# A change to a kernel

A Trainium2 kernel in raw Bass. Each change is traced through the code before it is run; then its result is given, and at the end why.

## The reference

~~~python
import numpy as np
import jax
import jax.numpy as jnp
def _softmax(x, axis=-1):
    return jax.nn.softmax(x, axis=axis)
def _gelu(x):
    return jax.nn.gelu(x, approximate=True)
def _silu(x):
    return jax.nn.silu(x)
def _sigmoid(x):
    return jax.nn.sigmoid(x)
def _layernorm(x, axis=-1, eps=1e-05):
    m = jnp.mean(x, axis=axis, keepdims=True)
    v = jnp.var(x, axis=axis, keepdims=True)
    return (x - m) / jnp.sqrt(v + eps)
def _scatter_add(tgt, idx, src, axis=0):
    return tgt.at[idx].add(src)
def _segment_sum(src, seg, n):
    return jax.ops.segment_sum(src, seg, n)
kernel_name = 'mk_gnn_resnorm_d2_gnn_r16_fe69d6'
def setup_inputs(seed: int=0):
    np.random.seed(seed)
    _w = jnp.asarray
    def _rec_inputs():
        import jax
        import jax.numpy as jnp
        _gk = jax.random.key(seed)
        x = -0.0004402 + 1 * jax.random.normal(jax.random.fold_in(_gk, 1), (6250, 16), jnp.float32)
        src = jax.random.randint(jax.random.fold_in(_gk, 2), (200000,), 0, 6250, jnp.int32)
        dst = jax.random.randint(jax.random.fold_in(_gk, 3), (200000,), 0, 6250, jnp.int32)
        _o = jnp.argsort(dst, stable=True)
        src = src[_o]
        dst = dst[_o]
        edge_attr_16 = -3.57403e-05 + 0.999761 * jax.random.normal(jax.random.fold_in(_gk, 12), (200000, 16), jnp.float32)
        return (x, src, dst, edge_attr_16)
    x, src, dst, edge_attr_16 = _rec_inputs()
    def _L0_gnn_setup():
        import jax, jax.numpy as jnp
        import numpy as np
        N_NODES = 1875
        N_EDGES = 18750
        IN_FEATS = 16
        OUT_FEATS = 16
        EDGE_DIM = 16
        key = jax.random.key(seed)
        ks = jax.random.split(key, 8)
        feat = jax.random.normal(ks[0], (N_NODES, IN_FEATS), dtype=jnp.float32)
        efeat = jax.random.normal(ks[1], (N_EDGES, EDGE_DIM), dtype=jnp.float32)
        W_msg = jax.random.normal(ks[2], (EDGE_DIM, IN_FEATS * OUT_FEATS), dtype=jnp.float32) * 0.1
        b_msg = jnp.zeros((IN_FEATS * OUT_FEATS,), dtype=jnp.float32)
        W_attn = jax.random.normal(ks[3], (EDGE_DIM, IN_FEATS * OUT_FEATS), dtype=jnp.float32) * 0.1
        b_attn = jnp.zeros((IN_FEATS * OUT_FEATS,), dtype=jnp.float32)
        src = jax.random.randint(ks[4], (N_EDGES,), 0, N_NODES, dtype=jnp.int32)
        dst = jax.random.randint(ks[5], (N_EDGES,), 0, N_NODES, dtype=jnp.int32)
        return {'feat': feat, 'efeat': efeat, 'W_msg': W_msg, 'b_msg': b_msg, 'W_attn': W_attn, 'b_attn': b_attn, 'src': src, 'dst': dst}
    _L0_gnn_all = _L0_gnn_setup()
    _L0_gnn_in = {k: v for k, v in _L0_gnn_all.items() if k in ('W_msg', 'b_msg', 'W_attn', 'b_attn')}
    del _L0_gnn_all
    def _L1_gnn_setup():
        import jax, jax.numpy as jnp
        import numpy as np
        N_NODES = 6250
        N_EDGES = 200000
        D_FEAT = 16
        key = jax.random.key(seed)
        k1, k2, k3 = jax.random.split(key, 3)
        x = jax.random.normal(k1, (N_NODES, D_FEAT), dtype=jnp.float32)
        edge_index = jax.random.randint(k2, (2, N_EDGES), 0, N_NODES, dtype=jnp.int64)
        edge_attr = jax.random.normal(k3, (N_EDGES, D_FEAT), dtype=jnp.float32)
        return {'x': x, 'edge_index': edge_index, 'edge_attr': edge_attr}
    _L1_gnn_all = _L1_gnn_setup()
    _L1_gnn_in = {k: v for k, v in _L1_gnn_all.items() if k in ()}
    del _L1_gnn_all
    return {'x': x, 'src': src, 'dst': dst, 'edge_attr_16': edge_attr_16, 'L0_gnn_W_msg': _L0_gnn_in['W_msg'], 'L0_gnn_b_msg': _L0_gnn_in['b_msg'], 'L0_gnn_W_attn': _L0_gnn_in['W_attn'], 'L0_gnn_b_attn': _L0_gnn_in['b_attn']}
def reference(x, src, dst, edge_attr_16, L0_gnn_W_msg, L0_gnn_b_msg, L0_gnn_W_attn, L0_gnn_b_attn):
    import jax
    import jax.numpy as jnp
    def _L0_gnn_ref(feat, efeat, W_msg, b_msg, W_attn, b_attn, src, dst):
        import jax, jax.numpy as jnp
        import numpy as np
        N_NODES = 1875
        N_EDGES = 18750
        IN_FEATS = 16
        OUT_FEATS = 16
        EDGE_DIM = 16
        N, in_f = feat.shape
        E = efeat.shape[0]
        w_m = (efeat @ W_msg + b_msg).reshape(E, in_f, -1)
        w_a = (efeat @ W_attn + b_attn).reshape(E, in_f, -1)
        h_src = feat[src][:, :, None]
        e1 = w_m * h_src
        e2 = w_a * h_src
        seg_max = jax.ops.segment_max(e2, dst, num_segments=N)
        ex = jnp.exp(e2 - seg_max[dst])
        denom = jax.ops.segment_sum(ex, dst, num_segments=N)
        attn = ex / denom[dst]
        ft = jax.ops.segment_sum(e1 * attn, dst, num_segments=N)
        return ft.sum(axis=1)
    def _L1_gnn_ref(x, edge_index, edge_attr):
        import jax, jax.numpy as jnp
        import numpy as np
        N_NODES = 6250
        N_EDGES = 200000
        D_FEAT = 16
        nb_node = x.shape[0]
        dst = edge_index[1]
        sums = jax.ops.segment_sum(edge_attr, dst, num_segments=nb_node)
        counts = jax.ops.segment_sum(jnp.ones((edge_attr.shape[0],), dtype=edge_attr.dtype), dst, num_segments=nb_node)
        denom = jnp.where(counts > 0, counts, jnp.ones_like(counts))
        return sums / denom[:, None]
    edge_index = jnp.stack([src, dst])
    x = _layernorm(x + _L0_gnn_ref(x, edge_attr_16, L0_gnn_W_msg, L0_gnn_b_msg, L0_gnn_W_attn, L0_gnn_b_attn, src, dst), axis=-1)
    x = _layernorm(x + _L1_gnn_ref(x, edge_index, edge_attr_16), axis=-1)
    return x
_drawn_inputs = setup_inputs
def setup_inputs(seed=0):
    import zlib
    import numpy as np
    out = dict(_drawn_inputs(seed))
    spreads = {'L0_gnn_b_msg': (0.0, 0.1), 'L0_gnn_b_attn': (0.0, 0.1)}
    factors = {}
    for name, (base, spread) in spreads.items():
        noise = np.random.default_rng([zlib.crc32(name.encode()), seed]).standard_normal(out[name].shape)
        drawn = base * np.exp(spread * noise) if base else spread * noise
        out[name] = jnp.asarray(drawn.astype(out[name].dtype))
    for name, factor in factors.items():
        out[name] = (out[name] * factor).astype(out[name].dtype)
    return out
~~~

## The kernel

This version passes the check below. Parts that the changes do not touch are left out, as marked.

~~~python
import concourse.bass as bass
from concourse import mybir
from contextlib import ExitStack
import math
N = 6250
E = 200000
L = 8
NC = 49
NP = 128 * NC
EB = 512
NB = 391
EC = 1563
# ... lines 13 to 17 left out
ARENA = 47878
RC = 240
NR = 128 * RC
RW = 64
# ... lines 22 to 24 left out
K = 100
# ... lines 26 to 41 left out
CAPS = [56, 45, 43, 41, 40, 40, 39, 38, 38, 37, 37, 36, 36, 36, 35, 35, 35, 34, 34, 34, 33, 33, 33, 32, 32, 32, 32, 31,
        31, 31, 30, 30, 30, 29, 29, 29, 28, 28, 28, 27, 27, 27, 26, 26, 25, 24, 24, 23, 21]
DEG = [c + c % 2 for c in CAPS]
BINS = 64
def sizes(d):
    return min((s for s in ([8] * e + [6] * f for e in range(9) for f in range(4)) if sum(s) == d), key=len)
GRP, FIRST, LAST = [], [], []
# ... lines 49 to 53 left out
NGR = len(GRP)
PAIR, FROM = [], []
# ... lines 56 to 83 left out
HMS = [g + 1 if GRP[g][0] == 0 else LAST[0] + 1 + GRP[g][0] for g in range(NGR)]
FINS = {USED[LAST[k]]: k for k in range(NC)}
NST = len(STEPS) + 4
def gnn_kernel(nc, xt, dst, src, ea, es, wc, cst, out):
    f32, bf16, i32 = mybir.dt.float32, mybir.dt.bfloat16, mybir.dt.int32
    ALU, ACT, AX = mybir.AluOpType, mybir.ActivationFunctionType, mybir.AxisListType
    RECD = nc.dram_tensor("rec_d", [EP, RW], i32, kind="Internal").ap()
    RTD = nc.dram_tensor("rt_d", [NR, 4], f32, kind="Internal").ap()
    NIDD = nc.dram_tensor("nid_d", [NR + 2], f32, kind="Internal").ap()
    E0D = nc.dram_tensor("e0_d", [NR], f32, kind="Internal").ap()
    CND = nc.dram_tensor("cn_d", [NR], f32, kind="Internal").ap()
    MKD = nc.dram_tensor("mk_d", [RC, MW], f32, kind="Internal").ap()
# ... lines 96 to 102 stand in the diff
        def sb(name, shape, dt=f32):
            return ctx.enter_context(nc.sbuf_tensor(name, shape, dt))
        def sem(name):
            return ctx.enter_context(nc.semaphore(name))
        AR = sb("AR", [128, ARENA])
        def arena(lowest=0):
            used = [lowest]
            def take(shape, dt=f32):
                size = math.prod(shape[1:])
                words = size // 2 if dt == bf16 else size
                lo = used[0]
                used[0] += words + words % 2
                assert used[0] <= ARENA, used[0]
                x = AR[0:shape[0], lo:lo + words]
                x = x if dt == f32 else x.bitcast(dt)
                dims = "abcd"[:len(shape) - 1]
                if len(shape) > 2:
                    x = x.rearrange(f"p ({' '.join(dims)}) -> p {' '.join(dims)}", **dict(zip(dims, shape[1:])))
                return x
            return take
        gen, reg = arena(), arena()
        prep = arena(ARENA - 32200)
        OH = prep([128, BINS, NC])
        CUM = prep([128, BINS, NC])
        KI = prep([128, NC], i32)
        KF = prep([128, NC])
        QFR = prep([128, NC])
# ... lines 130 to 136 stand in the diff
        FB = prep([128, NB])
        JK = prep([128, 512])
        WF = prep([17, 512])
        WD = prep([17, 512])
        FLW = prep([1, 512], bf16)
        WH = prep([17, 3, 512], bf16)
        WSQ = prep([17, 512])
        XL = prep([125, 800])
# ... lines 145 to 150 left out
        CS = sb("CS", [128, 884])
        IDN, TRI, E127 = CS[:, 0:128], CS[:, 128:256], CS[:, 256:257]
        NVAL, RID, IO8 = CS[:, 257:307], CS[:, 307:547], CS[:, 547:555]
        SENT, ONE = CS[0:1, 555:557], CS[0:1, 557:685]
        IOTA, CAPB = CS[:, 692:820], CS[:, 820:884]
        IDB = sb("IDB", [128, 128], bf16)
# ... lines 157 to 211 left out
        REC = gen([128, 4, L * RW])
        HM = gen([128, 2, L * 16])
        LT = sb("LT", [K, 3, L * 128], bf16)
# ... lines 215 to 238 left out
        FT, SA = (VALF[:, 16 * NC * k:16 * NC * k + 16 * NC].rearrange("p (c k) -> p c k", k=16) for k in range(2))
        XN = gen([128, NC, 16])
        Y = gen([128, NC, 16])
        Y2 = gen([128, NC, 16])
        ST = gen([128, 4, NC])
        RCN2 = gen([128, NC])
# ... lines 245 to 252 stand in the diff
        CM = reg([128, 2, NC])
        RRT = reg([128, 256])
        TPT = reg([128, 256])
# ... lines 256 to 277 stand in the diff
        PMB = PX[:, 0, :]
        PDN = PX[:, 1:3, :].rearrange("p b e -> p (b e)")
        PDR = PX[:, 2, :]
# ... lines 281 to 291 stand in the diff
        d_ro = [sem(f"d_ro{i}") for i in range(2)]
        d_bl = [sem(f"d_bl{i}") for i in range(8)]
        d_rec = [sem(f"d_rec{i}") for i in range(4)]
        d_mk = [sem(f"d_mk{i}") for i in range(3)]
        d_lt = [sem(f"d_lt{i}") for i in range(3)]
# ... lines 297 to 305 left out
        def fork(eng, regular, general):
            over = eng.alloc_register(f"over_{eng.engine.value}")
            eng.wait_ge(S["v_tot"], 1)
# ... lines 309 to 313 left out
        def hg_sem(g):
            return d_h[GRP[g][0] % 3][GRP[g][3]]
        def hg_count(g):
            k, j0, n, a = GRP[g]
            return 16 * sum(max(0, min(m, CAPS[x] - j)) for x, j, m, y in GRP[:g + 1] if x % 3 == k % 3 and y == a)
        def em(g, lo=0, hi=None):
            hi = GRP[g][2] if hi is None else hi
            return EMR[:, 512 * (AT[g] + lo):512 * (AT[g] + hi)]
        def feat(g, lo=0, hi=None):
# ... lines 323 to 330 stand in the diff
            sp.dma_start(CS[:, :], cst).then_inc(S["d_cs"], 16)
            sp.dma_start(FI[:, :], dst.rearrange("(b e) -> e b", e=EB)[0:1, :],
                         allow_slow_non_contiguous=True).then_inc(S["d_f"], 16)
            sp.dma_start(WF[:, :], wc).then_inc(S["d_w"], 16)
            sp.dma_start(XL[:, :], xt[0:N, :].rearrange("(p c) w -> p (c w)", p=125)).then_inc(S["d_x"], 16)
# ... lines 336 to 342 left out
            sp.wait_ge(S["v_w"], 2)
            sp.wait_ge(S["g_m"], 2)
            for k, part in enumerate((0, 0, 0, 1, 1, 2)):
                sp.dma_start(WS[16 * k:16 * k + 16, :], WH[0:16, part, :]).then_inc(S["d_w2"], 16)
            for k in range(3):
                sp.dma_start(WS[96 + k:97 + k, :], WH[16:17, k, :]).then_inc(S["d_w2"], 16)
            sp.dma_start(WS[99:100, :], FLW[:, :]).then_inc(S["d_w2"], 16)
            for q in range(2, NQE):
# ... lines 351 to 371 stand in the diff
                    sp.dma_start(out[p0 * NC:p1 * NC, :].rearrange("(p c) k -> p c k", c=NC), YB[p0:p1, :, :])\
                      .then_inc(S["d_out"], 16)
                sp.dma_start(out[127 * NC:N, :].unsqueeze(0), YB[127:128, 0:N - 127 * NC, :]).then_inc(S["d_out"], 16)
                sp.wait_ge(S["d_out"], 48)
            def general():
# ... lines 377 to 386 left out
                def record(q):
                    o, n = chunks[q]
                    sp.wait_ge(S["v_x3"], q + 1)
# ... lines 390 to 395 left out
                sp.wait_ge(S["g_b"], 8)
# ... lines 397 to 407 left out
                def mask(t):
# ... lines 409 to 411 left out
                    sp.dma_start(MK[:, t % 3, :], MKD[t:t + 1, :].broadcast_to([128, MW])).then_inc(d_mk[t % 3], 16)
                def copies(t):
                    if t >= 3:
                        sp.wait_ge(S["p_W"], 4 * (t - 3) + 4)
                    sp.dma_start(LT[99:100, t % 3, :], FLGD[t:t + 1, :]).then_inc(d_lt[t % 3], 16)
                    sp.wait_ge(S["a_T"], t + 1)
                    sp.dma_start(LT[48:80, t % 3, :], LT[0:32, t % 3, :]).then_inc(d_lt[t % 3], 16)
                    sp.dma_start(LT[80:96, t % 3, :], LT[0:16, t % 3, :]).then_inc(d_lt[t % 3], 16)
# ... lines 420 to 423 left out
                def masks(t, nt, pace):
# ... lines 425 to 431 left out
                    if t == 4:
                        sp.wait_ge(S["v_tr"], 12)
# ... lines 434 to 437 left out
                    if t == 6:
                        sp.wait_ge(S["d_fl"], 64)
                        for h in range(2):
                            for k in range(2):
                                sp.dma_start(FLG2[:, k, h, :], FLD[k:k + 1, :].broadcast_to([128, RC])).then_inc(S["d_fg"], 16)
                    if t == 8:
                        sp.dma_start(tiles[:, NS:RC, :], DI[:, :].unsqueeze(1).broadcast_to([128, RC - NS, DW])).then_inc(S["d_ini"], 16)
# ... lines 445 to 462 left out
                sp.dma_start(out[127 * NC:N, :].unsqueeze(0), Y2[127:128, 0:N - 127 * NC, :]).then_inc(S["d_out"], 16)
# ... lines 464 to 466 left out
        def _(g):
            g.memset(FLW[:, :], 0.0).then_inc(S["g_m"], 1)
            g.wait_ge(S["g_m"], 1)
            flv = FLW[:, :].rearrange("p (i a o) -> p i a o", a=2, o=16)
            g.memset(flv[:, :, 0, :], PADS).then_inc(S["g_m"], 1)
            g.memset(ONES[:, :], 1.0).then_inc(S["g_m"], 1)
            g.memset(LASTP[:, 0:1], 0.0).then_inc(S["g_m"], 1)
            g.wait_ge(S["g_m"], 4)
            g.memset(LT[96:99, :, :], 1.0).then_inc(S["g_m"], 1)
            g.wait_ge(S["g_m"], 5)
            g.memset(HGF[:, :], 0.0).then_inc(S["g_m"], 1)
            g.memset(NRM[:, :], 0.0).then_inc(S["g_m"], 1)
            dv = dst.rearrange("(b e) -> b e", e=EB)
            for c in range(50):
                g.wait_ge(S["v_q"], c // 5 + 1)
                if c >= 8:
                    g.wait_ge(S["v_blk"], c - 7)
                g.indirect_dma_start(BF[:, c % 8, :], None, dv,
                                     bass.IndirectOffsetOnAxis(ap=QI[:, c:c + 1], axis=0)).then_inc(d_bl[c % 8], 16)
            def regular():
                g.wait_ge(S["v_tab"], 1)
# ... lines 488 to 494 stand in the diff
                    g.indirect_dma_start(XE[:, lo:lo + 17 * DEG[k]], None, es,
                                         bass.IndirectOffsetOnAxis(ap=E0I[:, k:k + 1], axis=0)).then_inc(d_xe[k % 2], 16)
                def feats(k):
                    lo = 17 * roff[k % 2]
                    g.wait_ge(d_xe[k % 2], 16 * (k // 2 + 1))
                    if k >= 3:
                        g.wait_ge(S["v_mult"], FROM[LAST[k - 3] + 1])
                    for h in range(FIRST[k], LAST[k] + 1):
                        if h == FIRST[k] + 1 and k + 1 < NC:
                            runs_of(k + 1)
                        j0, n = GRP[h][1:3]
                        for j in range(j0, min(j0 + n, CAPS[k])):
                            g.indirect_dma_start(feat(h, j - j0, j - j0 + 1), None, xt,
                                                 bass.IndirectOffsetOnAxis(ap=XE[:, lo + 17 * j:lo + 17 * j + 1], axis=0))\
                             .then_inc(hg_sem(h), 16)
                def results(k):
                    g.wait_ge(S["a_out"], k + 1)
                    g.wait_ge(S["v_sa"], k + 1)
# ... lines 513 to 518 stand in the diff
                        results(k - 5)
                for k in range(NC - 5, NC):
                    results(k)
            def general():
                g.memset(M1[:, :], -1.0).then_inc(S["g_b"], 1)
                g.memset(DI[:, :], 0.0).then_inc(S["g_b"], 1)
                g.wait_ge(S["g_b"], 2)
                g.memset(DI[:, 0:256], 1.0).then_inc(S["g_b"], 1)
                g.memset(ZR[:, :], 0.0).then_inc(S["g_b"], 1)
                g.memset(CX[:, 0:1], -1.0).then_inc(S["g_b"], 1)
                g.memset(MC[:, :, :], 0.0).then_inc(S["g_b"], 1)
                g.memset(RSH[:, :, 0:1], 0.0).then_inc(S["g_b"], 1)
                g.memset(CSH[:, :, :, 0:1], 0.0).then_inc(S["g_b"], 1)
# ... lines 532 to 540 left out
                g.wait_ge(S["v_pc"], 1)
# ... lines 542 to 547 left out
                g.wait_ge(S["v_rr"], 3)
# ... lines 549 to 551 left out
                g.dma_start(NIDD[0:1].unsqueeze(0), SENT[:, 0:1]).then_inc(S["d_s1"], 16)
                g.dma_start(NIDD[NR + 1:NR + 2].unsqueeze(0), SENT[:, 1:2]).then_inc(S["d_s1"], 16)
# ... lines 554 to 560 left out
                g.wait_ge(S["v_tr"], 9)
                g.dma_start(MKD.rearrange("(h t) r -> t h r", h=2), MKT[:, :, :]).then_inc(S["d_mkd"], 16)
                g.wait_ge(S["v_rb"], 1)
                g.dma_start(FLGD.rearrange("(h t) (j r) -> t h j r", h=2, j=L), FLGT).then_inc(S["d_mkd"], 16)
                g.wait_ge(S["d_mkd"], 32)
                g.wait_ge(S["v_tr"], 18)
                def rows(t, cover):
# ... lines 568 to 570 left out
                    if t >= 4:
                        g.wait_ge(S["p_T"], t - 3)
                        g.wait_ge(S["v_hm"], t - 3)
                        g.wait_ge(S["v_ev"], t - 3)
# ... lines 575 to 584 left out
                g.wait_ge(S["v_gi"], 1)
# ... lines 586 to 596 left out
        def _(a):
            a.wait_ge(S["d_w"], 16)
            a.activation(WH[:, 0, :], WF[:, :], ACT.Copy).then_inc(S["a_w"], 1)
            a.wait_ge(S["v_w"], 1)
            a.activation(WH[:, 1, :], WD[:, :], ACT.Copy).then_inc(S["a_w"], 1)
            a.activation(WSQ[:, :], WF[:, :], ACT.Square).then_inc(S["a_sq"], 1)
            a.wait_ge(S["d_x"], 16)
            a.activation(XL[:, :], XL[:, :], ACT.Square).then_inc(S["a_sq"], 1)
            for q in range(NQE):
                n = min(QE, EC - QE * q)
                a.wait_ge(d_ea[q % 2], 16 * (q // 2 + 1))
                if q >= 2:
                    a.wait_ge(S["p_sq"], q - 1)
                a.activation(SQ[:, q % 2, 0:n, :], EAL[:, q % 2, 0:16 * n].rearrange("p (e w) -> p e w", w=16), ACT.Square)\
                 .then_inc(S["a_sq"], 1)
            def regular():
                def evac(g):
                    n = GRP[g][2]
# ... lines 615 to 621 stand in the diff
                        a.wait_ge(S["v_fin"], k)
                    a.activation(DNR, PDR, ACT.Copy).then_inc(S["a_dn"], 1)
                def invert(k):
                    a.wait_ge(S["a_dn"], k + 1)
                    a.activation(TPT, DNR[:, 0:256], ACT.Ln).then_inc(S["a_r"], 1)
                    a.wait_ge(S["a_r"], 2 * k + 1)
                    a.activation(RRT[:, :], TPT, ACT.Exp, scale=-1.0).then_inc(S["a_r"], 1)
                def result(k):
                    a.wait_ge(S["v_fin"], k + 1)
                    a.activation(OUTR[:, k, 0:16], FT2[:, k % 2, :], ACT.Copy, scale=POS[:, k:k + 1]).then_inc(S["a_out"], 1)
                def weights(g):
                    k, j0, n, x = GRP[g]
# ... lines 634 to 644 stand in the diff
                        x, w, shift = weights(c)
                        a.wait_ge(S["v_M"], GRP[c][0] + 1)
                        if c >= 1:
                            a.wait_ge(S["v_gm"], 2 * c)
                        a.activation(half(w), x[:, 0:w, :], ACT.Exp, bias=shift).then_inc(S["a_x"], 1)
                        a.wait_ge(S["a_x"], 2 * c + 1)
                        a.activation(x, x, ACT.Exp, bias=shift).then_inc(S["a_exp"], 1)
                    if c is not None:
                        a.wait_ge(S["a_exp"], c + 1)
                        a.wait_ge(S["v_gm"], 2 * c + 1)
                        a.activation(half(w), x[:, w:2 * w, :], ACT.Copy).then_inc(S["a_x"], 1)
                    if p is not None and p + 2 < NGR:
# ... lines 657 to 664 left out
            def general():
                def evac(t):
                    a.wait_ge(S["p_T"], t + 1)
                    if t >= 3:
                        a.wait_ge(S["p_W"], 4 * (t - 3) + 4)
                    a.activation(LT[0:48, t % 3, :], PTB[0:48, :], ACT.Copy).then_inc(S["a_T"], 1)
                def same(t):
# ... lines 672 to 675 left out
                    a.activation(U[:, t % 4, :], UA[:, :], ACT.Relu, bias=1.0, scale=-1.0).then_inc(S["a_u"], 1)
                    a.wait_ge(S["a_u"], 2 * t + 2)
                a.wait_ge(S["g_b"], 8)
                def product(t, j):
                    a.wait_ge(S["v_hm"], t + 1)
                    a.wait_ge(S["p_W"], 4 * t + 2)
                    for i in range(16):
                        x = a.activation(EM[:, t % 3, 512 * j + 32 * i:512 * j + 32 * i + 32],
                                         PW[:, j, 32 * i:32 * i + 32], ACT.Copy,
                                         scale=HM[:, t % 2, 16 * j + i:16 * j + i + 1])
                    x.then_inc(S["a_m"], 1)
                def sums(u):
                    a.wait_ge(S["p_sum"], u + 1)
                    if u >= 4:
                        a.wait_ge(d_st[u % 4], 16 * (u // 4))
                    a.activation(DNS[:, u % 4, :], PDN[:, 0:DW], ACT.Copy).then_inc(S["a_dn"], 1)
# ... lines 692 to 718 left out
                a.wait_ge(S["p_fx"], 1)
                a.activation(FXS[:, :, :], PW[0:120, :, :].rearrange("p (h b) w -> p h (b w)", h=2)[:, :, 0:DW], ACT.Copy)\
                 .then_inc(S["a_fx"], 1)
                for g in range(NG):
# ... lines 723 to 731 left out
                    a.activation(RR, LN, ACT.Exp, scale=-1.0).then_inc(S["a_r"], 1)
# ... lines 733 to 737 left out
        def _(pe):
            pe.wait_ge(S["d_cs"], 16)
            pe.wait_ge(S["v_p"], 1)
            pe.matmul(PMB[:, 0:NB], ONE, FF[:, :], start=True, stop=True).then_inc(S["p_f"], 1)
            pe.wait_ge(S["g_m"], 7)
            pe.wait_ge(S["a_sq"], 1)
            pe.matmul(PDR, ONES[0:17, :], WSQ[:, :], start=True, stop=True).then_inc(S["p_c"], 1)
            pe.wait_ge(S["v_id"], 1)
            for q in range(NQE):
                n = min(QE, EC - QE * q)
                pe.wait_ge(S["a_sq"], q + 3)
                for w in range(16):
                    i = pe.matmul(PW[:, q, 0:n], IDB[:, :], SQ[:, q % 2, 0:n, w], start=(w == 0), stop=(w == 15))
                i.then_inc(S["p_sq"], 1)
            pe.wait_ge(S["v_hist"], 1)
            pe.matmul(PMB[:, 0:BINS], TRI, CNTB[:, :], start=True, stop=True)
            pe.matmul(PMB[:, BINS:2 * BINS], ONES[:, :], CNTB[:, :], start=True, stop=True).then_inc(S["p_hist"], 1)
            pe.wait_ge(S["v_nrm"], 1)
            for x in range(2):
                i = pe.matmul(PDN[0:1, 128 * x:128 * x + 128], NRM[:, 4 + x:5 + x], IDN, start=True, stop=True)
            i.then_inc(S["p_v"], 1)
            def regular():
                for x, (c0, c1) in enumerate(CUTS):
                    pe.wait_ge(S["v_perm"], x + 1)
                    for c in range(c0, c1):
# ... lines 763 to 785 stand in the diff
                        lo = 128 * (PAIR[s][1] + j)
                        i = pe.matmul(PAIRS[s % 2][:, j, :], LT[:, g % 3, lo:lo + 128], WS[:, :], start=True, stop=True)
                    i.then_inc(S["p_W"], 1)
                def gsum(g, lo, hi):
                    k, j0, n, a = GRP[g]
                    for j in range(lo, min(hi, n)):
# ... lines 792 to 801 left out
                        if j == n - 1:
                            i.then_inc(S["p_g"], 1)
# ... lines 804 to 820 left out
            def general():
                pe.wait_ge(S["v_p"], 3)
                pe.matmul(PMB[:, 0:1], TRI, INC[:, NC - 1:NC], start=True, stop=True).then_inc(S["p_o"], 1)
                pe.wait_ge(S["v_p"], 4)
                pe.transpose(PMB[0:4, 0:128], F4[:, :, RC - 1], IDN).then_inc(S["p_x"], 1)
                pe.wait_ge(S["v_p"], 5)
                pe.transpose(PMB[:, 0:4], CX[:, 0:128], CS[0:4, 0:4]).then_inc(S["p_y"], 1)
                pe.wait_ge(S["d_tl"], 64)
                for h in range(2):
                    for k, a in enumerate((TN[:, :, 1:129], TE, TC)):
                        b = (PMB, PDN)[h]
                        pe.transpose(b[:, 128 * k:128 * k + 120], a[:, h, :], CS[0:120, 0:120]).then_inc(S["p_t"], 1)
                pe.wait_ge(S["d_w2"], 160)
                pe.wait_ge(S["v_id"], 1)
                def T(t):
                    pe.wait_ge(d_rec[t % 4], 16 * (t // 4 + 1))
                    if t >= 1:
                        pe.wait_ge(S["a_T"], t)
# ... lines 839 to 841 left out
                    i.then_inc(S["p_T"], 1)
                def W(t, k):
                    if k == 0:
                        pe.wait_ge(S["a_T"], t + 1)
                        pe.wait_ge(d_lt[t % 3], 48 * (t // 3 + 1))
# ... lines 847 to 854 left out
                    i.then_inc(S["p_W"], 1)
                def gsum(t, *slots):
                    for j in slots:
                        if j == 0:
# ... lines 859 to 861 left out
                            pe.matmul(PDN[:, 512:DW], U[:, t % 4, :], EV[:, t % 3, :], start=True, stop=True)\
                              .then_inc(S["p_S"], 1)
# ... lines 864 to 867 left out
                        if j == L - 1:
                            i.then_inc(S["p_sum"], 1)
                def products(t, nt, pace):
# ... lines 871 to 877 left out
                    if t < nt:
                        pe.wait_ge(S["v_rmax"], t + 1)
                        pe.transpose(PMB[:, 0:128], MX[:, 0:128], IDN)
                        pe.transpose(PMB[:, 128:256], MX[:, 128:256], IDN).then_inc(S["p_mT"], 1)
# ... lines 882 to 886 left out
                    if t < nt:
                        pe.wait_ge(S["v_scan"], 2 * t + 2)
                        pe.transpose(PMB[:, 256:384], MT[:, t % 2, 0:128], IDN)
                        pe.transpose(PMB[:, 384:512], MT[:, t % 2, 128:256], IDN).then_inc(S["p_MB"], 1)
# ... lines 891 to 896 left out
                pe.wait_ge(S["v_tr"], 18)
# ... lines 898 to 909 left out
                i.then_inc(S["p_lr"], 1)
# ... lines 911 to 916 left out
                i.then_inc(S["p_fx"], 1)
            fork(pe, regular, general)
        @block.vector
        def _(v):
            chain = [0]
            lk = ctx.enter_context(nc.semaphore("v_link"))
            def link(i):
                chain[0] += 1
                i.then_inc(lk, 1)
                v.wait_ge(lk, chain[0])
            v.wait_ge(S["d_cs"], 16)
            v.tensor_copy(IDB[:, :], IDN).then_inc(S["v_id"], 1)
            v.wait_ge(S["d_f"], 16)
            v.tensor_copy(FF[:, :], FI[:, :]).then_inc(S["v_p"], 1)
            v.wait_ge(S["a_w"], 1)
            v.tensor_tensor(WD[:, :], WF[:, :], WH[:, 0, :], ALU.subtract).then_inc(S["v_w"], 1)
            v.wait_ge(S["a_w"], 2)
            v.tensor_tensor(WH[:, 2, :], WD[:, :], WH[:, 1, :], ALU.subtract).then_inc(S["v_w"], 1)
            v.wait_ge(S["p_f"], 1)
            link(v.tensor_copy(FB[:, :], PMB[:, 0:NB]))
            for g5 in range(10):
# ... lines 938 to 942 left out
                v.tensor_copy(QI[:, s], QF[:, s]).then_inc(S["v_q"], 1)
            for c in range(50):
                v.wait_ge(d_bl[c % 8], 16 * (c // 8 + 1))
                v.tensor_scalar(JK[:, :], BF[:, c % 8, :], NVAL[:, c:c + 1], None, ALU.is_lt, ALU.add,
                                accum_out=CB[:, c:c + 1]).then_inc(S["v_blk"], 1)
                v.wait_ge(S["v_blk"], c + 1)
# ... lines 949 to 954 left out
            v.wait_ge(S["g_m"], 7)
            link(v.tensor_copy(LASTP[:, 1:BINS + 1], CUM[:, :, NC - 1]))
            v.tensor_tensor(CNTB[:, :], LASTP[:, 1:BINS + 1], LASTP[:, 0:BINS], ALU.subtract).then_inc(S["v_hist"], 1)
            for q in range(NQE):
                v.wait_ge(S["p_sq"], q + 1)
                i = v.tensor_reduce(NRM[:, q:q + 1], PW[:, q, 0:min(QE, EC - QE * q)], AX.X, ALU.max)
            link(i)
            v.wait_ge(S["a_sq"], 2)
            v.tensor_reduce(NRM[0:125, 5:6], XL[:, :], AX.X, ALU.max)
            link(v.tensor_reduce(NRM[:, 4:5], NRM[:, 0:NQE], AX.X, ALU.max))
            v.wait_ge(S["p_c"], 1)
            v.tensor_reduce(WID[:, 2:3], PX[0:1, 2, :], AX.X, ALU.max).then_inc(S["v_nrm"], 1)
            v.wait_ge(S["p_v"], 1)
# ... lines 968 to 970 left out
            v.wait_ge(S["p_hist"], 1)
# ... lines 972 to 977 left out
            v.scalar_tensor_tensor(TOT[:, :], SUF[0:1, 0:1], 128.0 * NC - 0.5, VIO[0:1, :], ALU.is_lt, ALU.add).then_inc(S["v_tot"], 1)
            common = chain[0]
            def regular():
# ... lines 981 to 995 left out
                for c0, c1 in CUTS:
                    m = c1 - c0
                    v.tensor_tensor(OHQ[:, c0:c1, :], QFR[:, c0:c1].unsqueeze(2).broadcast_to([128, m, 128]),
                                    IOTA.unsqueeze(1).broadcast_to([128, m, 128]), ALU.is_equal)
                    link(v.tensor_tensor(OHK[:, c0:c1, :], KF[:, c0:c1].unsqueeze(2).broadcast_to([128, m, NC]),
                                         IOTA[:, 0:NC].unsqueeze(1).broadcast_to([128, m, NC]), ALU.is_equal))
                    for x, val in enumerate((NVAL[:, 0:NC], SS[:, 0:NC], DG[:, :])):
                        i = v.tensor_tensor(RH[:, c0:c1, x, :], OHK[:, c0:c1, :],
                                            val[:, c0:c1].unsqueeze(2).broadcast_to([128, m, NC]), ALU.mult)
                    i.then_inc(S["v_perm"], 1)
                v.wait_ge(S["p_perm"], 1)
                v.tensor_copy(E0I, PDN[:, NC:2 * NC])
                v.tensor_copy(NODE, PDN[:, 0:NC])
# ... lines 1009 to 1039 stand in the diff
                        v.wait_ge(hg_sem(g), hg_count(g))
                    if lo == FIRST[k]:
                        v.wait_ge(S["v_ev"], k + 1)
                    n = sum(GRP[g][2] for g in range(lo, hi))
                    h = feat(lo, 0, n).rearrange("p (j i) -> p j i", i=16)
                    v.tensor_tensor(h, h, FLR2[:, k % 2, j0:j0 + n].unsqueeze(2).broadcast_to([128, n, 16]), ALU.max)\
                     .then_inc(S["v_hm"], 1)
                def mult(s):
                    g, j = PAIR[s]
                    k = GRP[g][0]
                    if j == 0:
                        v.wait_ge(S["v_hm"], HMS[g])
                        if OLD[g] is not None:
                            v.wait_ge(S["p_g"], OLD[g] + 1)
                    v.wait_ge(S["p_W"], s + 1)
                    w = PAIRS[s % 2].rearrange("p j (i c) -> p (j i) c", c=32)
                    hb = feat(g, j, j + 2).unsqueeze(2).broadcast_to([128, 32, 32])
                    x = s - FROM[FIRST[k]]
                    v.tensor_tensor_reduce(em(g, j, j + 2).rearrange("p (x c) -> p x c", c=32), w, hb, 1.0, LOW, ALU.mult, ALU.max,
                                           accum_out=MXC[:, k % 2, x:x + 1]).then_inc(S["v_mult"], 1)
                def collapse(k):
                    n = FROM[LAST[k] + 1] - FROM[FIRST[k]]
                    v.wait_ge(S["v_mult"], FROM[LAST[k] + 1])
                    link(v.tensor_reduce(CM[:, 0, k:k + 1], MXC[:, k % 2, 0:n], AX.X, ALU.max))
                    v.tensor_scalar(CM[:, 1, k:k + 1], CM[:, 0, k:k + 1], -1.0, None, ALU.mult).then_inc(S["v_M"], 1)
                def gm(g, h):
                    w = 8 * GRP[g][2]
                    v.wait_ge(S["a_x"], 2 * g + 1 + h)
                    y = em(g).rearrange("p (x a o) -> p x a o", a=2, o=16)[:, w * h:w * h + w, 1, :]
# ... lines 1069 to 1075 stand in the diff
                        v.wait_ge(S["a_out"], k - 1)
                    d = DNR
                    link(v.tensor_tensor(TPT, d[:, 0:256], RRT, ALU.mult))
                    link(v.scalar_tensor_tensor(TPT, TPT, 2.0, RRT, ALU.subtract, ALU.mult))
                    link(v.tensor_tensor(TPT, d[:, 256:512], TPT, ALU.mult))
                    v.tensor_reduce(FT2[:, k % 2, :], TPT.rearrange("p (i o) -> p o i", o=16), AX.X, ALU.add).then_inc(S["v_fin"], 1)
                def layernorm(k):
                    link(v.tensor_reduce(STN[:, 0, :], YA, AX.X, ALU.add))
                    link(v.tensor_scalar(STN[:, 3, :], STN[:, 0, :], 1.0 / 16, None, ALU.mult))
                    link(v.tensor_tensor(YC, YA, wide(STN[:, 3, :]), ALU.subtract))
                    link(v.tensor_tensor(YB, YC, YC, ALU.mult))
                    link(v.tensor_reduce(STN[:, 0, :], YB, AX.X, ALU.add))
# ... lines 1088 to 1135 left out
                v.wait_ge(S["d_yl"], 16)
# ... lines 1137 to 1139 left out
                layernorm(1).then_inc(S["v_ln"], 1)
            def general():
                chain[0] = common
                def diff(q):
                    n, x = chunks[q][1], RB[:, q % 2, :, 0:16]
                    v.wait_ge(d_xi[q % 2], 16 * (q // 2 + 1))
                    v.tensor_tensor(RB[:, q % 2, 0:n, 16:32], x[:, 0:n, :], x.bitcast(bf16)[:, 0:n, 1::2], ALU.subtract)\
                     .then_inc(S["v_x1"], 1)
                def low(q):
                    n, x = chunks[q][1], RB[:, q % 2, :, 16:32]
                    v.wait_ge(S["v_x1"], q + 1)
                    v.tensor_tensor(RB[:, q % 2, 0:n, 32:48], x[:, 0:n, :], x.bitcast(bf16)[:, 0:n, 1::2], ALU.subtract)\
                     .then_inc(S["v_x3"], 1)
# ... lines 1153 to 1159 left out
                v.wait_ge(S["g_b"], 8)
                i = v.tensor_tensor_scan(INC[:, :], NRW[:, :], ZR[:, 0:NC], 0.0, ALU.add, ALU.add)
                i.then_inc(S["v_p"], 2)
                v.wait_ge(S["v_p"], 3)
                link(v.tensor_tensor(T1[:, :], INC[:, :], NRW[:, :], ALU.subtract))
                v.wait_ge(S["p_o"], 1)
# ... lines 1166 to 1171 left out
                v.tensor_tensor(SI[:, :], T1[:, :], NV[:, :, 3], ALU.add).then_inc(S["v_pc"], 1)
# ... lines 1173 to 1188 left out
                v.tensor_copy(GI[:, :], G1[:, :]).then_inc(S["v_gi"], 1)
# ... lines 1190 to 1193 left out
                v.tensor_copy(CY[:, :], F4[:, :, RC - 1]).then_inc(S["v_p"], 1)
                v.wait_ge(S["p_x"], 1)
                link(v.tensor_copy(CT[:, :], PMB[0:4, 0:128]))
                v.tensor_tensor_scan(CX[:, 1:129], CT[:, :], CT[:, :], -1.0, ALU.max, ALU.max).then_inc(S["v_p"], 1)
                v.wait_ge(S["p_y"], 1)
# ... lines 1199 to 1204 left out
                v.tensor_scalar(RCN[:, :], R1[:, :], float(L), 0.0, ALU.min, ALU.max).then_inc(S["v_rr"], 1)
                v.wait_ge(S["v_rr"], 1)
                link(v.scalar_tensor_tensor(R1[:, :], R3[:, :], -1.0, R2[:, :], ALU.mult, ALU.mult))
                v.tensor_tensor(RE[:, :], R2[:, :], R1[:, :], ALU.add).then_inc(S["v_rr"], 1)
                v.scalar_tensor_tensor(RN[:, :], R3[:, :], float(N), F5[:, 0, :], ALU.mult, ALU.max).then_inc(S["v_rr"], 1)
                v.wait_ge(S["d_tl"], 64)
                mk = MKT[:, :, :].rearrange("t h (k r) -> t h k r", k=5)
                v.tensor_copy(mk[:, :, 0, :], TN[:, :, 1:129]).then_inc(S["v_tr"], 1)
                v.tensor_tensor(mk[:, :, 1, :], TN[:, :, 1:129], TN[:, :, 0:128], ALU.not_equal).then_inc(S["v_tr"], 1)
                v.tensor_tensor(mk[:, :, 3, :], TN[:, :, 1:129], TN[:, :, 2:130], ALU.not_equal).then_inc(S["v_tr"], 1)
                v.wait_ge(S["v_tr"], 3)
                v.tensor_scalar(mk[:, :, 1, :], mk[:, :, 1, :], BIG, None, ALU.mult).then_inc(S["v_tr"], 1)
                v.tensor_scalar(mk[:, :, 3, :], mk[:, :, 3, :], BIG, None, ALU.mult).then_inc(S["v_tr"], 1)
                v.wait_ge(S["v_tr"], 5)
                v.memset(mk[:, :, 1, 0:1], BIG).then_inc(S["v_tr"], 1)
                v.memset(mk[:, :, 3, 127:128], BIG).then_inc(S["v_tr"], 1)
                v.wait_ge(S["v_tr"], 7)
                v.tensor_copy(mk[:, :, 2, :], mk[:, :, 1, :]).then_inc(S["v_tr"], 1)
                v.tensor_copy(mk[:, :, 4, :], mk[:, :, 3, :]).then_inc(S["v_tr"], 1)
                v.tensor_tensor(FLT[:, :, 0:1], TN[:, :, 1:2], TN[:, :, 0:1], ALU.is_equal).then_inc(S["v_tr"], 1)
                v.tensor_tensor(FLT[:, :, 1:2], TN[:, :, 128:129], TN[:, :, 1:2], ALU.is_equal).then_inc(S["v_tr"], 1)
# ... lines 1226 to 1229 left out
                v.tensor_tensor(FLT[:, :, 1:2], FLT[:, :, 1:2], FLT[:, :, 0:1], ALU.mult).then_inc(S["v_tr"], 1)
# ... lines 1231 to 1234 left out
                        v.tensor_copy(a[:, 120 * h:120 * h + 120], b[:, 128 * k:128 * k + 120]).then_inc(S["v_tr"], 1)
# ... lines 1236 to 1238 left out
                v.tensor_scalar(VAL[:, :, :], INV[:, :, :], -1.0, 1.0, ALU.mult, ALU.add).then_inc(S["v_rb"], 1)
                v.wait_ge(S["v_rb"], 2)
                v.scalar_tensor_tensor(FLO[:, :, :], VAL[:, :, :], LOW, INV[:, :, :], ALU.mult, ALU.add).then_inc(S["v_rb"], 1)
# ... lines 1242 to 1249 left out
                def edges(t):
                    if t >= 3:
                        v.wait_ge(S["p_S"], t - 2)
                    ef = REC[:, t % 4, :].rearrange("p (j w) -> p j w", w=RW)[:, :, 0:16]
# ... lines 1254 to 1432 left out
~~~

## The check

Each version is built for the chip and then run in the instruction-level simulator with its race detector on. The run must end, and the outputs must be finite and agree with the reference within bounds. A version can fail by a data race, a semaphore race, a deadlock, NaN or inf, wrong values, a read of memory that it has not written, or a refusal by the build. The simulator fills memory that was never written with NaN and refuses most reads of bytes that still belong to an earlier tile. The race detector takes semaphore waits and drains, with what follows from them, as order. Queue order serves between TensorE's matmuls and transposes, except in the row-tile case below; on another engine it does not order a compute instruction's write after an earlier compute instruction's read, whatever the distance. It also counts as data races, when nothing orders them, two engines on one PSUM bank and 32-partition quadrant, reads included; two matmuls from different row tiles of one tiling mode into one bank and quadrant; and two Pool instructions in which different Q7 cores both read or both write the same 16 partitions, the cores being counted from each operand's start partition. A wait on an engine's compute instruction covers its earlier compute instructions. Most reads of SBUF or PSUM bytes last written under another tensor's name are refused, padding included.

## Change 1, to the kernel above

~~~diff
--- before.py
+++ after.py
@@ -96,7 +96,6 @@
     FLD = nc.dram_tensor("fl_d", [2, RC], f32, kind="Internal").ap()
     FLGD = nc.dram_tensor("flg_d", [RC, L * 128], bf16, kind="Internal").ap()
     YD = nc.dram_tensor("y_d", [NP, 32], f32, kind="Internal").ap()
-    FLD2 = nc.dram_tensor("fl2_d", [NC, BINS * 128], bf16, kind="Internal").ap()
     DTD = nc.dram_tensor("dt_d", [ZROW + 1, DW], f32, kind="Internal").ap()
     ctx = ExitStack()
     with ctx:
@@ -130,7 +129,6 @@
         OHK = prep([128, NC, NC])
         RH = prep([128, NC, 3, NC])
         OHQ = prep([128, NC, 128])
-        FLTW = prep([NC, BINS * 64])
         ONES = prep([128, 128])
         FI = prep([1, NB], i32)
         FF = prep([1, NB])
@@ -245,8 +243,9 @@
         hoff = [0, 16 * DEG[0], 16 * (DEG[0] + DEG[1])]
         HGF = reg([128, 16 * (DEG[0] + DEG[1] + DEG[2])])
         roff = [0, DEG[0]]
-        RCT = reg([128, DEG[0] + DEG[1], 48])
         XE = reg([128, 17 * (DEG[0] + DEG[1])], i32)
+        RM = reg([128, DEG[0], 16])
+        XP = reg([128, DEG[0] + DEG[1], K], bf16)
         VLD = reg([128, BINS])
         FLR2 = reg([128, 2, BINS])
         MXC = reg([128, 2, 28])
@@ -256,22 +255,20 @@
         DNR = reg([128, 512])
         FT2 = reg([128, 2, 16])
         OUTR = reg([128, NC, 32])
-        XNN = reg([128, NC, 16])
         RCG = reg([128, NC])
         DEGR = reg([128, NC])
         POS = reg([128, NC])
         NODE = reg([128, NC], i32)
         E0I = reg([128, NC], i32)
-        DEGT = reg([NC, 128])
         EMR = reg([128, RING * 512])
         YN = EMR[:, 0:32 * NC].rearrange("p (c w) -> p c w", w=32)
         YA, YB, YC = (EMR[:, 16 * NC * (2 + x):16 * NC * (3 + x)].rearrange("p (c w) -> p c w", w=16) for x in range(3))
         STN = EMR[:, 16 * NC * 5:16 * NC * 5 + 4 * NC].rearrange("p (x c) -> p x c", c=NC)
+        XNN = EMR[:, 16 * NC * 6:16 * NC * 7].rearrange("p (c w) -> p c w", w=16)
         SUF = sb("SUF", [128, BINS])
         CNTB = sb("CNTB", [128, BINS])
         LASTP = sb("LASTP", [128, BINS + 1])
         VIO = sb("VIO", [128, 1])
-        FLT2 = FLTW.bitcast(bf16).rearrange("p (j q) -> p j q", q=128)
         PW = ctx.enter_context(nc.psum_tensor("PW", [128, 4, 512], f32))
         PTB = ctx.enter_context(nc.psum_tensor("PTB", [128, L * 128], bf16))
         PX = ctx.enter_context(nc.psum_tensor("PX", [128, 3, 512], f32))
@@ -281,11 +278,11 @@
         PAIRS = [PW[:, 0:2, :], PW[:, 2:4, :]]
         EXP = PX[:, 0:2, :].rearrange("p b e -> p (b e)")
         names = """d_cs d_f d_w d_w2 d_sr d_i0 d_ini d_sc0 d_rl d_s1 d_tl d_mkd d_out d_xn d_fl d_fg d_lr d_fx
-            v_hm v_ev v_x1 v_x3 v_tot v_id v_hist v_perm v_tab v_degt v_flg v_low v_M v_sa v_ln v_p v_pc v_q v_blk v_rr v_tr v_rb v_w v_gi
+            v_hm v_ev v_x1 v_x3 v_tot v_id v_hist v_perm v_tab v_low v_M v_sa v_ln v_p v_pc v_q v_blk v_rr v_tr v_rb v_w v_gi
             v_mult v_tree v_rmax v_scan v_gm v_sub v_ex v_fx v_e v_var v_fin
-            p_f p_o p_x p_y p_t p_T p_W p_mT p_S p_MB p_sum p_lr p_fx p_hist p_perm p_deg p_g
+            p_f p_o p_x p_y p_t p_T p_W p_mT p_S p_MB p_sum p_lr p_fx p_hist p_perm p_g
             a_w a_T a_exp a_mc a_dn a_z a_u a_r a_m a_ex a_fx
-            g_m g_b d_flg d_sc d_x a_sq p_sq p_c p_v v_nrm a_x a_out d_y d_yl""".split()
+            g_m g_b d_sc d_x a_sq p_sq p_c p_v v_nrm a_x a_p a_out d_y d_yl""".split()
         S = {n: sem(n) for n in names}
         d_xi = [sem(f"d_xi{i}") for i in range(2)]
         d_hg = [sem(f"d_hg{i}") for i in range(2)]
@@ -323,8 +320,15 @@
             k, j0, n, a = GRP[g]
             hi = n if hi is None else hi
             return HGF[:, hoff[k % 3] + 16 * (j0 + lo):hoff[k % 3] + 16 * (j0 + hi)]
-        def rct(k):
-            return RCT[:, roff[k % 2]:roff[k % 2] + DEG[k], :]
+        def edge(k):
+            lo = 17 * roff[k % 2]
+            return XE[:, lo:lo + 17 * DEG[k]].bitcast(f32).rearrange("p (j w) -> p j w", w=17)[:, :, 1:17]
+        def part(k, lo, hi):
+            return XP[:, roff[k % 2]:roff[k % 2] + DEG[k], lo:hi]
+        def upper(x):
+            return x.bitcast(bf16)[:, :, 1::2]
+        def twice(x):
+            return x.unsqueeze(2).broadcast_to([128, x.shape[1], 2, 16])
         block = ctx.enter_context(nc.Block())
         @block.sync
         def _(sp):
@@ -351,21 +355,8 @@
                 sp.wait_ge(S["a_sq"], q + 1)
                 features(q)
             def regular():
-                sp.wait_ge(S["v_flg"], 1)
-                sp.dma_start(FLD2, FLT2.rearrange("p j q -> p (j q)")).then_inc(S["d_flg"], 16)
+                sp.wait_ge(S["d_y"], 16 * NC)
                 sp.dma_start(XNN, xt[0:NP, :].rearrange("(p c) k -> p c k", c=NC)).then_inc(S["d_xn"], 16)
-                sp.wait_ge(S["d_flg"], 16)
-                def copies(g):
-                    k, j0, n, a = GRP[g]
-                    if g >= 3:
-                        sp.wait_ge(S["p_W"], FROM[g - 2])
-                    sp.dma_start(LT[99:100, g % 3, 0:128 * n], FLD2[k:k + 1, 128 * j0:128 * (j0 + n)]).then_inc(d_lt[g % 3], 16)
-                    sp.wait_ge(S["a_T"], g + 1)
-                    sp.dma_start(LT[48:80, g % 3, 0:128 * n], LT[0:32, g % 3, 0:128 * n]).then_inc(d_lt[g % 3], 16)
-                    sp.dma_start(LT[80:96, g % 3, 0:128 * n], LT[0:16, g % 3, 0:128 * n]).then_inc(d_lt[g % 3], 16)
-                for g in range(NGR):
-                    copies(g)
-                sp.wait_ge(S["d_y"], 16 * NC)
                 sp.dma_start(YN[:, :, :], YD.rearrange("(p c) w -> p c w", c=NC)).then_inc(S["d_yl"], 16)
                 sp.wait_ge(S["v_ln"], 1)
                 for p0, p1 in ((0, 112), (112, 127)):
@@ -488,7 +479,9 @@
                 g.wait_ge(S["g_m"], 6)
                 def runs_of(k):
                     if k >= 2:
-                        g.wait_ge(S["v_ev"], k - 1)
+                        g.wait_ge(S["v_x1"], k - 1)
+                        g.wait_ge(S["v_sa"], k - 1)
+                        g.wait_ge(S["a_p"], 4 * (k - 2) + 3)
                         for h in range(FIRST[k - 2], LAST[k - 2] + 1):
                             g.wait_ge(hg_sem(h), hg_count(h))
                     lo = 17 * roff[k % 2]
@@ -513,6 +506,8 @@
                     g.indirect_dma_start(YD, bass.IndirectOffsetOnAxis(ap=NODE[:, k:k + 1], axis=0), OUTR[:, k, :], None)\
                      .then_inc(S["d_y"], 16)
                 runs_of(0)
+                g.memset(XP[:, :, 96:99], 1.0).then_inc(S["g_m"], 1)
+                g.memset(XP[:, 0:roff[1] + 1:roff[1], 99], 0.0).then_inc(S["g_m"], 1)
                 for k in range(NC):
                     feats(k)
                     if k >= 5:
@@ -615,7 +610,7 @@
                     a.wait_ge(S["p_T"], g + 1)
                     if g >= 3:
                         a.wait_ge(S["p_W"], FROM[g - 2])
-                    a.activation(LT[0:48, g % 3, 0:128 * n], PTB[0:48, 0:128 * n], ACT.Copy).then_inc(S["a_T"], 1)
+                    a.activation(LT[:, g % 3, 0:128 * n], PTB[0:K, 0:128 * n], ACT.Copy).then_inc(S["a_T"], 1)
                 def sums(k):
                     a.wait_ge(S["p_g"], LAST[k] + 1)
                     if k >= 1:
@@ -634,11 +629,34 @@
                     return em(g).rearrange("p (x a o) -> p x a o", a=2, o=16)[:, :, 0, :], 8 * n, CM[:, 1, k:k + 1]
                 def half(w):
                     return EXP[:, 0:16 * w].rearrange("p (x o) -> p x o", o=16)
+                def first(k):
+                    d = DEG[k]
+                    a.wait_ge(S["v_ev"], k + 1)
+                    if k >= 2:
+                        a.wait_ge(S["p_T"], LAST[k - 2] + 1)
+                    a.activation(part(k, 99, 100)[:, 1:d, :], VLD[:, 1:d].unsqueeze(2), ACT.Relu, bias=1.0, scale=-1.0).then_inc(S["a_p"], 1)
+                    h = upper(edge(k))
+                    a.activation(part(k, 0, 96).rearrange("p j (x w) -> p j x w", x=2)[:, :, :, 0:16], twice(h), ACT.Copy)\
+                     .then_inc(S["a_p"], 1)
+                    a.activation(part(k, 80, 96), h, ACT.Copy).then_inc(S["a_p"], 1)
+                def second(k):
+                    a.wait_ge(S["v_x1"], k + 1)
+                    if k >= 2:
+                        a.wait_ge(S["p_T"], LAST[k - 2] + 1)
+                    a.activation(part(k, 0, 96).rearrange("p j (x w) -> p j x w", x=2)[:, :, :, 16:32], twice(upper(RM[:, 0:DEG[k], :])),
+                                 ACT.Copy).then_inc(S["a_p"], 1)
                 a.wait_ge(S["g_m"], 6)
+                first(0)
+                second(0)
                 evac(0)
                 evac(1)
                 for i in range(NST + 1):
                     p, c = STEPS[i] if i < len(STEPS) else (None, None)
+                    for k in range(1, NC):
+                        if p == FIRST[k] - 4:
+                            first(k)
+                        if p == FIRST[k] - 3:
+                            second(k)
                     if i - 2 in FINS:
                         sums(FINS[i - 2])
                     if c is not None:
@@ -763,23 +781,22 @@
                         i = pe.matmul(PDN[:, 0:3 * NC], OHQ[:, c, :], RH[:, c, :, :].rearrange("p v k -> p (v k)"),
                                       start=(c == 0), stop=(c == NC - 1))
                 i.then_inc(S["p_perm"], 1)
-                pe.wait_ge(S["v_tab"], 1)
-                pe.transpose(PMB[0:NC, 0:128], DEGR[:, :], IDN).then_inc(S["p_deg"], 1)
+                pe.wait_ge(S["g_m"], 9)
                 pe.wait_ge(S["d_w2"], 160)
                 pe.wait_ge(S["v_id"], 1)
                 def T(g):
                     k, j0, n, a = GRP[g]
                     pe.wait_ge(S["v_x3"], k + 1)
+                    pe.wait_ge(S["a_p"], 4 * k + 4)
                     if g >= 1:
                         pe.wait_ge(S["a_T"], g)
                     for j in range(n):
-                        i = pe.transpose(PTB[0:48, 128 * j:128 * j + 128], rct(k)[:, j0 + j, :].bitcast(bf16)[:, 1::2], IDB[:, :])
+                        i = pe.transpose(PTB[0:K, 128 * j:128 * j + 128], part(k, 0, K)[:, j0 + j, :], IDB[:, :])
                     i.then_inc(S["p_T"], 1)
                 def W(g, x):
                     s = FROM[g] + x
                     if x == 0:
                         pe.wait_ge(S["a_T"], g + 1)
-                        pe.wait_ge(d_lt[g % 3], 48 * (g // 3 + 1))
                     if s >= 2:
                         pe.wait_ge(S["v_mult"], s - 1)
                     for j in range(2):
@@ -1009,31 +1026,28 @@
                 v.tensor_copy(DEGR, PDN[:, 2 * NC:3 * NC]).then_inc(S["v_tab"], 1)
                 v.wait_ge(S["v_tab"], 1)
                 v.tensor_scalar(POS, DEGR, 0.0, None, ALU.is_gt)
-                v.wait_ge(S["p_deg"], 1)
-                link(v.tensor_scalar(DEGT, PMB[0:NC, 0:128], 1.0, None, ALU.max))
-                v.tensor_tensor(FLT2, DEGT.unsqueeze(1).broadcast_to([NC, BINS, 128]),
-                                IOTA[0:NC, 0:BINS].unsqueeze(2).broadcast_to([NC, BINS, 128]), ALU.is_le).then_inc(S["v_flg"], 1)
                 def valid(k):
                     d = DEG[k]
                     if k >= 2:
                         v.wait_ge(S["v_hm"], HMS[LAST[k - 2]])
+                    if k >= 1:
+                        v.wait_ge(S["a_p"], 4 * (k - 1) + 1)
                     link(v.tensor_scalar(VLD[:, 0:d], IOTA[:, 0:d], DEGR[:, k:k + 1], None, ALU.is_lt))
                     link(v.tensor_scalar(FLR2[:, k % 2, 0:d], VLD[:, 0:d], LOW, 1.0, ALU.mult, ALU.add))
-                    if k >= 2:
-                        v.wait_ge(S["p_T"], LAST[k - 2] + 1)
                     v.wait_ge(d_xe[k % 2], 16 * (k // 2 + 1))
-                    lo = 17 * roff[k % 2]
-                    ef = XE[:, lo:lo + 17 * d].bitcast(f32).rearrange("p (j w) -> p j w", w=17)[:, :, 1:17]
-                    v.tensor_tensor(rct(k)[:, :, 0:16], ef, VLD[:, 0:d].unsqueeze(2).broadcast_to([128, d, 16]), ALU.mult)\
+                    v.tensor_tensor(edge(k), edge(k), VLD[:, 0:d].unsqueeze(2).broadcast_to([128, d, 16]), ALU.mult)\
                      .then_inc(S["v_ev"], 1)
                 def diff(k):
                     v.wait_ge(S["v_ev"], k + 1)
-                    x = rct(k)[:, :, 0:16]
-                    v.tensor_tensor(rct(k)[:, :, 16:32], x, x.bitcast(bf16)[:, :, 1::2], ALU.subtract).then_inc(S["v_x1"], 1)
+                    if k >= 1:
+                        v.wait_ge(S["a_p"], 4 * k)
+                    v.tensor_tensor(RM[:, 0:DEG[k], :], edge(k), upper(edge(k)), ALU.subtract).then_inc(S["v_x1"], 1)
                 def low(k):
                     v.wait_ge(S["v_x1"], k + 1)
-                    x = rct(k)[:, :, 16:32]
-                    v.tensor_tensor(rct(k)[:, :, 32:48], x, x.bitcast(bf16)[:, :, 1::2], ALU.subtract).then_inc(S["v_x3"], 1)
+                    if k >= 2:
+                        v.wait_ge(S["p_T"], LAST[k - 2] + 1)
+                    x = RM[:, 0:DEG[k], :]
+                    v.tensor_tensor(part(k, 32, 48), x, upper(x), ALU.subtract).then_inc(S["v_x3"], 1)
                 def floors(lo, hi):
                     k, j0 = GRP[lo][0:2]
                     for g in range(lo, hi):
@@ -1069,7 +1083,7 @@
                     v.tensor_tensor(y, y, EXP[:, 0:16 * w].rearrange("p (x o) -> p x o", o=16), ALU.mult).then_inc(S["v_gm"], 1)
                 def mean(k):
                     v.wait_ge(S["v_ev"], k + 1)
-                    v.tensor_reduce(OUTR[:, k, 16:32], rct(k)[:, :, 0:16].rearrange("p j i -> p i j"), AX.X, ALU.add).then_inc(S["v_sa"], 1)
+                    v.tensor_reduce(OUTR[:, k, 16:32], edge(k).rearrange("p j i -> p i j"), AX.X, ALU.add).then_inc(S["v_sa"], 1)
                 def weigh(k):
                     v.wait_ge(S["a_r"], 2 * k + 2)
                     if k >= 2:
~~~

### Trace

1. The hunks in order.
- FLD2 (DRAM) goes.
- prep loses FLTW (BINS*64 = 4096 words); later prep buffers slide down.
- reg loses RCT; XE follows HGF, and RM [128,56,16] and XP [128,102,100] bf16 are new.
- XNN moves into EMR; DEGT and FLT2 go.
- Semaphores v_degt, v_flg, p_deg, d_flg go; a_p is new.
- `rct` becomes `edge`, `part`, `upper`, `twice`.
- SP drops the LT copies, and loads XNN after d_y.
- Pool `runs_of` waits on v_x1, v_sa, a_p; two XP memsets bring g_m to 9.
- ACT `evac` copies all 100 rows of PTB; `first` and `second` fill XP.
- PE drops the degree transpose and d_lt wait, and adds g_m 9 and a_p waits; `T` transposes 100 columns of XP.
- Vector drops DEGT/FLT2; `valid`, `diff`, `low`, `mean` use XE, RM, XP.

2. Space. DEG starts 56, 46, 44. Old words before EMR: HGF 2336, RCT 4896, XE 1734, VLD 64, FLR2 128, MXC 56, CM 98, RRT and TPT 512, DNR 512, FT2 32, OUTR 1568, XNN 784, five tables 250, DEGT 128: 13098. New: minus 4896, 784 and 128, plus RM 896 and XP 5100: 13286. EMR moves up 188 words (752 bytes). Taking these as the only reg allocations, the old space allowed (47878-13098)/512 = 67 blocks, and the new allows 34592/512 = 67. RING is left out, but any value that fitted still fits. prep shrinks.

3. Does early writing of XP hit live prep data? prep starts at 47878-32200 = 15678. XP spans words 4966 to 10066, so no. EMR overlaps prep, whose later buffers moved. The first `mult` follows `p_W`; PE has by then waited for d_w2 160 (the WH and FLW reads), finished the permutation matmuls over OHQ and RH, and Vector has waited for p_perm. ACT's reads of WF and XL lie behind a_sq, and PE's reads of SQ behind p_sq. No reader of a moved buffer stays open in the printed lines.

4. XP layout, wanted as hi, mid, low, hi, mid, hi, three ones, flag. `first` writes halves of 48 at 0:16, giving columns 0-15 and 48-63, then 80-95. `second` writes 16-31 and 64-79. `low` writes 32-47. Pool writes 96:99 and the flag of rows 0 and 56 (`0:roff[1]+1:roff[1]` = 0:57:56). `first` writes the flag of rows 1..d-1. All 100 columns of each row j < DEG[k] have a writer. The old flag was max(deg,1) <= j; the new one is Relu(1-VLD), thus j >= deg, with 0 at j=0. Equal. `low` now rounds to bf16 where the upper half was taken before, which is no less accurate.

5. Operand legality. `edge` has pitch 17 words; its bf16 upper halves start at a multiple of 2 bytes, and the Trainium skill's page on SBUF asks only element alignment. `twice` makes an input of partition plus (d,2,16), step 0 in the middle; the output has partition plus the same three. That is within the four-dimension operand. PTB is one 2 KiB bank; its output is 100 partitions, 8*128 bf16 at most, and ACT reads partitions 0:100 into LT, which has K=100. Every transpose has 128 columns, so the paired-slot rule for bf16 transposes closes: runs are even and aligned.

6. a_p counts. Bin k gives three from `first` and one from `second`: 4k+1 flag, 4k+2 and 4k+3 hi, 4k+4 mid. Order on ACT for k=1: FIRST[1]=7, so `first(1)` at p=3, `second(1)` at p=4. The smallest DEG is 22 = 8+8+6, three groups, so `second(k)` always precedes `first(k+1)`. evac(7) comes at p=5, after both. Last bin: the same distances, and FIRST[48]-4 exists.

7. Readers against writers.
- VLD: `valid(k)` waits a_p 4(k-1)+1, which is the read by `first(k-1)`.
- RM: `diff(k)` waits a_p 4k, which is `second(k-1)`. It must also follow Vector's own read in `low(k-1)`. The wait on v_ev k+1 is met by `valid(k)`, and a wait on an instruction covers earlier ones, given that `low(k-1)` is issued before `valid(k)`. That call order is left out.
- XP: `first`, `second` and `low` each wait p_T LAST[k-2]+1. PE waits v_x3 k+1, a_p 4k+4 and g_m 9.
- The XP memset touches columns 96-98 and flag rows 0 and 56; ACT writes flag rows 1..55 and 57 up. Disjoint.

8. XE reuse. `valid` now multiplies in place on words 1..16 of each 17; Pool's gathers take word 0 as index, so the bytes are disjoint. Refill for k waits v_x1 k-1 (diff(k-2)), v_sa k-1 (mean(k-2)), a_p 4(k-2)+3 (both hi copies) and the hg semaphores (index reads). For k=2: v_x1 1, v_sa 1, a_p 3. Every reader of bin 0 is covered. Last, k=48: a_p 187 = 4*46+3, covered likewise.

9. Can these waits close a cycle? `runs_of(2)` sits in `feats(1)` after the gathers of group 7, so the rest of bin 1 waits for mean(0), diff(0) and first(0). floors(1) on Vector waits those gathers. This stalls if mean(0) or diff(0) is issued after floors(1). The old code needed mean(k) before `valid(k+2)` only, which does not settle it; the lines that call `mean`, `valid`, `diff` and `low` are left out. ACT's `first(k)` at p=FIRST[k]-4 needs v_ev k+1, earlier than T needed v_x3 before; the same left-out calls decide it. At the start: valid(0) has no a_p wait, first(0) follows v_ev 1, second(0) follows v_x1 1, then valid(1) and diff(1) pass on a_p 1 and 4. T(0) passes on a_p 4. No printed cycle.

10. LT. Row 99 and rows 48:96 came by DMA; now evac(g) writes all, after p_W FROM[g-2], which covers the reads of group g-3. The earlier Pool memset of LT rows 96:99 is g_m 5, and ACT waits g_m 6. W waits a_T g+1. The d_lt wait can go, since no DMA writes LT.

11. PE lost v_tab. Its next PX writes come in gsum, behind ACT and Vector results. T(0) waits v_x3 1, after Vector's copies out of PDN. ACT's first EXP write waits v_M 1, which also follows them. No bank conflict opens. Vector's removed PMB read leaves nothing behind.

12. XNN in EMR takes words 4704 to 5488, past STN's end at 4116. SP loads it after d_y 784, which follows every a_out, thus every v_fin and p_g, so EMR is idle. Vector's d_xn wait is in left-out lines; it would hang only if placed before the bins are done, and XNN is needed only beside YN.

13. Weighing. Every new access with printed ordering closes, and the data layout equals the old one. The riskiest new access is the XE refill over `edge(k-2)`, closed by `g.wait_ge(S["v_sa"], k - 1)` with the v_x1 and a_p waits beside it. The remaining doubt is a deadlock through Vector's unprinted call order. The forecast is a pass.

Verdict before the run: it passes the check (chance of passing: 76 in 100).

### Result

The version passed the check. It also gave the right result on a Trainium2 chip.

## Why change 1 passed

A near version produced NaN or inf:

~~~text
NonfiniteError: dt.float32@AR_set+10924:[[47878, 128], [1, 256]]_acted has 5632 nonfinite elements, 17.1875%
~~~

From that version to this one:

~~~diff
--- before.py
+++ after.py
@@ -508,4 +508,5 @@
                 runs_of(0)
                 g.memset(XP[:, :, 96:99], 1.0).then_inc(S["g_m"], 1)
+                g.memset(XP[:, 0:roff[1] + 1:roff[1], 99], 0.0).then_inc(S["g_m"], 1)
                 for k in range(NC):
                     feats(k)
@@ -634,5 +635,5 @@
                     if k >= 2:
                         a.wait_ge(S["p_T"], LAST[k - 2] + 1)
-                    a.activation(part(k, 99, 100), VLD[:, 0:d].unsqueeze(2), ACT.Relu, bias=1.0, scale=-1.0).then_inc(S["a_p"], 1)
+                    a.activation(part(k, 99, 100)[:, 1:d, :], VLD[:, 1:d].unsqueeze(2), ACT.Relu, bias=1.0, scale=-1.0).then_inc(S["a_p"], 1)
                     h = upper(edge(k))
                     a.activation(part(k, 0, 96).rearrange("p j (x w) -> p j x w", x=2)[:, :, :, 0:16], twice(h), ACT.Copy)\
@@ -781,5 +782,5 @@
                                       start=(c == 0), stop=(c == NC - 1))
                 i.then_inc(S["p_perm"], 1)
-                pe.wait_ge(S["g_m"], 8)
+                pe.wait_ge(S["g_m"], 9)
                 pe.wait_ge(S["d_w2"], 160)
                 pe.wait_ge(S["v_id"], 1)
~~~

The easiest break is the flag column of padding rows. The table has 128*49 = 6272 places for 6250 nodes, so 22 have degree 0. The old flag compared `max(DEGR, 1)` with the slot, which kept slot 0 unflagged even there. The new Relu over `1 - VLD` alone would flag slot 0 of those 22.

`g.memset(XP[:, 0:roff[1] + 1:roff[1], 99], 0.0)` fixes rows 0 and 56 at zero, the slot-0 rows of both parities. ACT writes only rows `1:d`, and `pe.wait_ge(S["g_m"], 9)` puts the memset before the first transpose.

In the near version ACT wrote the flag of slot 0 too. With every slot of a padding row flagged with `PADS`, all its exponentials likely vanish and the denominator is 0, so Ln gives -inf. The message fits: 5632/256 = 22 rows, and 5632 of 32768 is 17.1875%. The words before `DNR` in the new layout add to 10924, so the access is `DNR[:, 0:256]`, the input of the Ln.

The deciding rule comes from the code: each padding row needs one unflagged slot. The message confirms the count and the buffer. The version also ran right on the chip.

The trace in hindsight. The forecast was right. Step 4 decided it: it compared `max(deg,1) <= j` with Relu(1-VLD) "and 0 at j=0" and found them equal. It did not say that a zero denominator depends on this. Step 9's doubt about a cycle through the unprinted calls of `mean`, `valid`, `diff` and `low` is settled for this build by the pass, as is step 12's about the Vector wait on d_xn. Step 2 rested on an assumption about the reg allocations; the message's 10924 agrees with it up to `DNR`. Step 7 rested on an unprinted call order.

To carry over. When a padding flag computed from a clamped degree is rebuilt from a plain validity mask, check rows of degree 0: keep one slot unflagged, or the softmax denominator can be zero before the Ln. Check also which write owns that slot and which wait orders it.
